# A change to a kernel

A Trainium2 kernel in raw Bass. Each change is traced through the code before it is run; then its result is given, and at the end why.

## The inputs

From the reference program:

~~~python
kernel_name = 'mk_recurrent_d1_jaxref_r4_987214'
_drawn_inputs = setup_inputs
def setup_inputs(seed: int=0):
    np.random.seed(seed)
    _w = jnp.asarray
    def _L0_attn_setup():
        import jax, jax.numpy as jnp
        import numpy as np
        import math
        FACTOR = 1
        key = jax.random.key(seed)
        x = jax.random.normal(key, (8, 128, 1024), dtype=jnp.float32)
        return {'x': x}
    _L0_attn_in = _L0_attn_setup()
    def _L0_ffn_setup():
        import jax, jax.numpy as jnp
        import numpy as np
        LORA_SCALING = 1.0 / 2.0
        def _qlora_linear(x, wq, A, B):
            w = jnp.tile(wq, (1, 4))
            base = x @ w.T
            lora = x @ A.T @ B.T
            return base + lora * LORA_SCALING
        key = jax.random.key(seed)
        ks = jax.random.split(key, 10)
        d, h, r = (1024, 2752, 2)
        return {'x': jax.random.normal(ks[0], (16, 1, d), dtype=jnp.float32), 'w1q': jax.random.normal(ks[1], (h, d // 4), dtype=jnp.float32) * 0.02, 'a1': jax.random.normal(ks[2], (r, d), dtype=jnp.float32) * 0.02, 'b1': jax.random.normal(ks[3], (h, r), dtype=jnp.float32) * 0.02, 'w3q': jax.random.normal(ks[4], (h, d // 4), dtype=jnp.float32) * 0.02, 'a3': jax.random.normal(ks[5], (r, d), dtype=jnp.float32) * 0.02, 'b3': jax.random.normal(ks[6], (h, r), dtype=jnp.float32) * 0.02, 'w2q': jax.random.normal(ks[7], (d, h // 4), dtype=jnp.float32) * 0.02, 'a2': jax.random.normal(ks[8], (r, h), dtype=jnp.float32) * 0.02, 'b2': jax.random.normal(ks[9], (d, r), dtype=jnp.float32) * 0.02}
    _L0_ffn_in = _L0_ffn_setup()
    _d = {'L0_attn_x': _L0_attn_in['x'], 'L0_ffn_w1q': _L0_ffn_in['w1q'], 'L0_ffn_a1': _L0_ffn_in['a1'], 'L0_ffn_b1': _L0_ffn_in['b1'], 'L0_ffn_w3q': _L0_ffn_in['w3q'], 'L0_ffn_a3': _L0_ffn_in['a3'], 'L0_ffn_b3': _L0_ffn_in['b3'], 'L0_ffn_w2q': _L0_ffn_in['w2q'], 'L0_ffn_a2': _L0_ffn_in['a2'], 'L0_ffn_b2': _L0_ffn_in['b2']}
    _x0 = _d['L0_attn_x']
    _d['L0_attn_x'] = jax.random.normal(jax.random.fold_in(jax.random.key(seed), 1), (2, 2048, 1024), dtype=_x0.dtype)
    del _x0
    return _d
def setup_inputs(seed=0):
    import zlib
    import numpy as np
    out = dict(_drawn_inputs(seed))
    spreads = {}
    factors = {'L0_ffn_a1': 8.0,
     'L0_ffn_b1': 8.0,
     'L0_ffn_a3': 8.0,
     'L0_ffn_b3': 8.0,
     'L0_ffn_a2': 8.0,
     'L0_ffn_b2': 8.0}
    for name, (base, spread) in spreads.items():
        noise = np.random.default_rng([zlib.crc32(name.encode()), seed]).standard_normal(out[name].shape)
        drawn = base * np.exp(spread * noise) if base else spread * noise
        out[name] = jnp.asarray(drawn.astype(out[name].dtype))
    for name, factor in factors.items():
        out[name] = (out[name] * factor).astype(out[name].dtype)
    return out
~~~

## The kernel

This version passes the check below. Parts that the changes do not touch are left out, as marked.

~~~python
import numpy as np
from contextlib import ExitStack
import concourse.bass as bass
from concourse import mybir
F32, F32R, F16 = mybir.dt.float32, mybir.dt.float32r, mybir.dt.float16
BF16, I32, U32 = mybir.dt.bfloat16, mybir.dt.int32, mybir.dt.uint32
ACT = mybir.ActivationFunctionType
ALU = mybir.AluOpType
AX_X = mybir.AxisListType.X
RADD = bass.bass_isa.ReduceOp.add
P = 128
L = 1024
TOK = 4096
G = 512
NG = TOK // G
HID = 2752
HQ = HID // 4
HN = HQ // P
TAIL = HQ - HN * P
NP_ = 4 * HN + 2
W2 = 2 * TAIL
DQ = L // 4
EPS = 1e-5
TOPK = 6
NH = 6
ZB = (NP_ + 3) // 4
HALF = L // 2
N_LAG = HALF + 1
NF = 128
FREQS = 0xd572de56c7995422a316d99c91a36e97d54268dafbedb20d2a38062f384e642b
GAP = 112.0
R_SCALE = 8.0
# ... lines 33 to 35 left out
ROUND = 1.5 * 2.0 ** 23
BLOCK = (0, 6, 12, 18, NP_)
NB = len(BLOCK) - 1
def pair_rows(p):
    return P if p < 4 * HN else W2
def pair_col(p):
    return p * P if p < 4 * HN else 4 * HN * P + (p - 4 * HN) * W2
def hidden_order():
    o = [j * HQ + n * P + np.arange(P) for n in range(HN) for j in range(4)]
    o += [j * HQ + HN * P + np.arange(TAIL) for j in range(4)]
    return np.concatenate(o)
# ... lines 47 to 50 left out
    def table(fn, a, b):
        return fn(w * ((a[:, None] * b[None, :]) % L)).reshape(-1, P, len(b)).transpose(1, 0, 2)
# ... lines 53 to 62 left out
def build(nc, d):
    x_d = d["x"].rearrange("(n p) c -> n p c", p=P)
    out_d = d["out"].rearrange("(n p) c -> n p c", p=P)
    with ExitStack() as ctx:
        place = [1152]
        def sb(name, shape, dt, at=None):
            size = int(np.prod(shape[1:])) * (2 if dt in (F16, BF16) else 4)
            offset = place[0] if at is None else at
            if at is None:
                place[0] += (size + 31) // 32 * 32
            return nc.alloc_sbuf_tensor_at(name, shape, dt, offset=offset)
        def sem(name):
            return ctx.enter_context(nc.semaphore(name))
# ... lines 76 to 78 left out
        w2_h = sb("w2_h", [P, HN + 1, L], F32R)
        w2l_at = place[0]
        w2_l = sb("w2_l", [P, HN + 1, L], F32R)
# ... lines 82 to 157 left out
        def block_cols(b):
            return pair_col(BLOCK[b]), pair_col(NP_ - 1) + W2 if b == NB - 1 else pair_col(BLOCK[b + 1])
        def raw_block(b):
            lo, hi = block_cols(b)
            return sb(f"raw_w{b}", [P, 2, 2, hi - lo], F32, at=(w2l_at, w2h_at)[b // 2] + 12288 * (b % 2))
        raw_w = [raw_block(b) for b in range(NB)]
        raw_w2 = sb("raw_w2", [P, HN + 1, L], F32, at=w2l_at)
        raw_b = sb("raw_b", [P, NP_ // 2, P], F32, at=bst_at)
        a_raw = sb("a_raw", [4, L], F32, at=o_at)
# ... lines 167 to 174 left out
        def slot(name, k, rows=P):
            return sb(name, [rows, G], F32, at=h_at + 4 * G * k)
        zq = [slot("zq0", 4, 6), slot("zq1", 5, 6), slot("zq2", 0, 6)]
        z2f = slot("z2f", 1, 6)
# ... lines 179 to 182 left out
        def psum(name, shape, dt=F32):
            return ctx.enter_context(nc.psum_tensor(name, shape, dt))
        gb = [psum(f"g{i}", [P, 512]) for i in range(3)]
        ub = [psum(f"u{i}", [P, 512]) for i in range(3)]
        zb = psum("zb", [P, 512])
        mb = psum("mb", [P, 512])
        DN = (1, 2, 0, 2)
        x_banks = [gb[0], ub[0], gb[1], ub[1], gb[2], ub[2], mb, zb]
        XA, XD = (6, 0, 2, 4), (7, 1, 3, 5)
        c_loaded, a_loaded, b_loaded, i_loaded = sem("c_loaded"), sem("a_loaded"), sem("b_loaded"), sem("i_loaded")
        w_loaded = [sem(f"w_loaded{b}") for b in range(NB)]
        w2_loaded = sem("w2_loaded")
        x_loaded = [sem("x0_loaded"), sem("x1_loaded")]
        xr_loaded = [sem("xr0_loaded"), sem("xr1_loaded")]
        ft_loaded, xt_loaded = sem("ft_loaded"), sem("xt_loaded")
        stored = [sem("stored0"), sem("stored1")]
        abc_loaded, a_ready, a_done = sem("abc_loaded"), sem("a_ready"), sem("a_done")
        x_ready, xa_done, xd_done = sem("x_ready"), sem("xa_done"), sem("xd_done")
        z0_ready, z0_high, hl2_done = sem("z0_ready"), sem("z0_high"), sem("hl2_done")
        wsum_done, wtop_ready, wtop_done = sem("wsum_done"), sem("wtop_ready"), sem("wtop_done")
        wall_ready, wscl_done = sem("wall_ready"), sem("wscl_done")
        wh_done, wl_done, w2h_done, w2l_done = sem("wh_done"), sem("wl_done"), sem("w2h_done"), sem("w2l_done")
        b_hi_done, b_sc_done, b_done = sem("b_hi_done"), sem("b_sc_done"), sem("b_done")
        a2_done, zeroed = sem("a2_done"), sem("zeroed")
        stats_done, dev_done, normed = sem("stats_done"), sem("dev_done"), sem("normed")
        diff_done, ab_done, sum_done, hl_done = sem("diff_done"), sem("ab_done"), sem("sum_done"), sem("hl_done")
        z_done, zs_done, zt_ready, zst_done = sem("z_done"), sem("zs_done"), sem("zt_ready"), sem("zst_done")
        c_ready, sq_done, i_ready, gap_done = sem("c_ready"), sem("sq_done"), sem("i_ready"), sem("gap_done")
        rest_done, rall_done = sem("rest_done"), sem("rall_done")
        g_ready, u_ready, sil_done, mult_done = sem("g_ready"), sem("u_ready"), sem("sil_done"), sem("mult_done")
        acc_done, hfh_done, hfl_done = sem("acc_done"), sem("hfh_done"), sem("hfl_done")
        z2_done, zq_done, zsum_done = sem("z2_done"), sem("zq_done"), sem("zsum_done")
        zh2_done, z2_read = sem("zh2_done"), sem("z2_read")
        dn_ready, dn_read, final_done = sem("dn_ready"), sem("dn_read"), sem("final_done")
        def at_pair(i, p):
            return i * NP_ + p + 1
        def at_tile(i, q, per=1, n=1):
            return i * 4 * per + q * per + n
        def at_group(i, per, n):
            return i * per + n
        STATS_AT, NORM_AT = (0, 4, 9, 14), (1, 6, 11, 16)
        Z_AT = {2 + 5 * q + r: (q, r) for q in range(4) for r in range(4)}
        C_AT, I_AT = (5, 9), (11, 15)
        def front_buf(i, q):
            if i == 0 and q >= 2:
                return xrs[q - 2], xr_loaded[q - 2], 16
            return xfs[q % 2], x_loaded[q % 2], 16 * (2 * i + q // 2 if i else 1)
        def normal_buf(i, q):
            return (xn, xfs[1], xrs[0], xrs[1])[q] if i == 0 else xn
        def at_sum(i, q, k):
            return 3 * q + k if i == 0 else 6 + 12 * (i - 1) + 3 * q + k
        def at_z(i, q, r=0):
            return 16 * (i - 1) + 4 * q + r
        LOW_AT = {5 * b + k - 4: (b, k) for b in range(1, NB) for k in range(5)}
        HIGH_AT = {0: 1, 4: 2, 9: 3}
        W2_AT = {16: 0, 18: 1, 20: 2}
        block = ctx.enter_context(nc.Block())
        @block.sync
        def _(sp):
            def front_read(q):
                sp.wait_ge(x_ready, 8)
                if q < 2:
                    sp.wait_ge(sum_done, at_sum(0, q, 1))
                else:
                    sp.wait_ge(hl2_done, q - 1)
                sp.wait_ge(diff_done, at_tile(0, q))
            def front_load(i, q):
                buf, loaded, _n = front_buf(i, q)
                if i == 1 and q == 0:
                    sp.wait_ge(normed, 1)
                elif i == 1 and q == 1:
                    front_read(1)
                elif i:
                    sp.wait_ge(normed, at_tile(i, q - 2) if q >= 2 else at_tile(i - 1, q + 2))
                sp.dma_start(buf[:], x_d[i * 4 + q]).then_inc(loaded, 16)
            def again_load(i, q):
                if q >= 2:
                    sp.wait_ge(final_done, at_tile(i, q - 2))
                elif i:
                    sp.wait_ge(final_done, at_tile(i - 1, q + 2))
                else:
                    front_read(q + 2)
                sp.dma_start(xrs[q % 2][:], x_d[i * 4 + q]).then_inc(xr_loaded[q % 2], 16)
            def ft_load(i, q):
                if q == 0 and i:
                    sp.wait_ge(c_ready, at_group(i - 1, 2, 2))
                sp.wait_ge(ab_done, at_tile(i, q, 3, 3))
                sp.dma_start_transpose(ft[:, :, q * P:(q + 1) * P], ab[:]).then_inc(ft_loaded, 16)
            def xt_load(i, q):
                if q == 0 and i:
                    sp.wait_ge(u_ready, at_pair(i - 1, NP_ - 1))
                if i:
                    sp.wait_ge(hl_done, at_tile(i, q) - 2)
                elif q < 2:
                    sp.wait_ge(hl_done, q + 1)
                else:
                    sp.wait_ge(hl2_done, q - 1)
                sp.dma_start_transpose(xt[:, :, q * P:(q + 1) * P], hl[:, q, :]).then_inc(xt_loaded, 16)
            def store(i, q):
                sp.wait_ge(final_done, at_tile(i, q))
                sp.dma_start(out_d[i * 4 + q], ob[q % 2][:]).then_inc(stored[q % 2], 16)
# ... lines 284 to 287 left out
            def block_load(b):
                lo, hi = block_cols(b)
                for m, name in enumerate(("w1t", "w3t")):
                    sp.dma_start(raw_w[b][:, m], d[name][:, :, lo:hi]).then_inc(w_loaded[b], 16)
# ... lines 292 to 310 left out
            front_load(1, 1)
            sp.wait_ge(wl_done, 8)
            sp.dma_start(raw_w2[:], d["w2t"]).then_inc(w2_loaded, 16)
            for i in range(NG):
                again_load(i, 0)
# ... lines 316 to 336 left out
        def _(pool):
            tt, cp = nc.gpsimd.tensor_tensor, nc.gpsimd.tensor_copy
            def spread(i, q):
                n = i * 4 + q
                pool.wait_ge(stats_done, n + 1)
                tt(ve[:, q:q + 1], mv[:, q, 1:2], three[:, 0:1], ALU.add).then_inc(dev_done, 1)
                tt(nm[:, q:q + 1], mv[:, q, 0:1], three[:, 2:3], ALU.mult)
                pool.wait_ge(dev_done, 3 * n + 1)
                tt(rs[:, q:q + 1], ve[:, q:q + 1], three[:, 1:2], ALU.pow).then_inc(dev_done, 1)
                pool.wait_ge(dev_done, 3 * n + 2)
                tt(nm[:, q:q + 1], nm[:, q:q + 1], rs[:, q:q + 1], ALU.mult).then_inc(dev_done, 1)
            def differences(i, q):
                n, x = i * 4 + q, normal_buf(i, q)
                pool.wait_ge(normed, n + 1)
                if i == 0:
                    pool.wait_ge(hl_done, 2)
                    if q:
                        pool.wait_ge(ab_done, 3 * n)
                tt(yh[:], x[:, 0:HALF], x[:, HALF:L], ALU.subtract).then_inc(diff_done, 1)
                if n:
                    pool.wait_ge(ft_loaded, 16 * n)
                pool.wait_ge(diff_done, n + 1)
                tt(ab[:, 1:DQ], yh[:, 1:DQ], yh[:, HALF - 1:DQ:-1], ALU.subtract).then_inc(ab_done, 1)
                tt(ab[:, DQ + 1:HALF], yh[:, 1:DQ], yh[:, HALF - 1:DQ:-1], ALU.add).then_inc(ab_done, 1)
                cp(ab[:, 0:DQ + 1:DQ], yh[:, 0:DQ + 1:DQ]).then_inc(ab_done, 1)
            def sums(i, q):
                n, x = i * 4 + q, normal_buf(i, q)
                pool.wait_ge(normed, n + 1)
                if i:
                    pool.wait_ge(ab_done, 3 * n + 3)
                tt(yh[:], x[:, 0:HALF], x[:, HALF:L], ALU.add).then_inc(sum_done, 1)
                pool.wait_ge(sum_done, at_sum(i, q, 1))
                tt(xq[:], yh[:, 0:DQ], yh[:, DQ:HALF], ALU.add).then_inc(sum_done, 1)
                if i and q == 0:
                    pool.wait_ge(xt_loaded, 16 * 4 * i)
                pool.wait_ge(sum_done, at_sum(i, q, 2))
                cp(hl[:, q, 0:DQ], xq[:]).then_inc(sum_done, 1)
                pool.wait_ge(sum_done, at_sum(i, q, 3))
                tt(hl[:, q, DQ:HALF], xq[:], hl[:, q, 0:DQ], ALU.subtract).then_inc(hl_done, 1)
            for n, value in enumerate((EPS, -0.5, -1.0)):
                nc.gpsimd.memset(three[:, n:n + 1], value).then_inc(zeroed, 1)
            nc.gpsimd.memset(ones[:], 1.0).then_inc(zeroed, 1)
            pool.wait_ge(zeroed, 4)
            for q in range(4):
                spread(0, q)
            sums(0, 0)
            sums(0, 1)
            nc.gpsimd.memset(zs[:], 0.0).then_inc(zeroed, 1)
            for q in range(4):
                differences(0, q)
            pool.wait_ge(c_loaded, 16 * 3)
            for u in range(3):
                cp(a2st[:, :, 2 * u:2 * u + 2], raw_a2[:]).then_inc(a2_done, 1)
            for i in range(NG):
                if i + 1 < NG:
                    for q in range(4):
                        spread(i + 1, q)
                        differences(i + 1, q)
                        sums(i + 1, q)
                pool.wait_ge(rest_done, i + 1)
                nc.gpsimd.partition_all_reduce(rest_all[:], rest[:], P, RADD).then_inc(rall_done, 1)
        @block.scalar
        def _(act):
            def A(out, in_, f=ACT.Identity, **kw):
                return nc.scalar.activation(out, in_, f, **kw)
            def normalise(i, q):
                n = i * 4 + q
                act.wait_ge(dev_done, 3 * n + 3)
                if i:
                    if i == 1 and q == 0:
                        act.wait_ge(x_ready, 8)
                        act.wait_ge(sum_done, at_sum(0, 0, 1))
                        act.wait_ge(diff_done, 1)
                    else:
                        act.wait_ge(z_done, at_z(i, q))
                        act.wait_ge(sum_done, at_sum(i, q, -2))
                A(normal_buf(i, q)[:], front_buf(i, q)[0][:], scale=rs[:, q:q + 1], bias=nm[:, q:q + 1]).then_inc(normed, 1)
            def z_copy(i):
                act.wait_ge(zt_ready, i)
                A(zst[:], mb[:], ACT.Copy).then_inc(zst_done, 1)
            def square(i, c):
                act.wait_ge(c_ready, at_group(i, 2, c + 1))
                A(sq[:, c, :], mb[:], ACT.Square, scale=1.0 / R_SCALE).then_inc(sq_done, 1)
            def gate(i, p):
                n = pair_rows(p)
                act.wait_ge(g_ready, at_pair(i, p))
                if p >= 2:
                    act.wait_ge(mult_done, at_pair(i, p - 2))
                A(sil[0:n, p % 2, :], gb[p % 3][0:n, :], ACT.Silu, scale=winv[0:n, 2 * (p // 6):2 * (p // 6) + 1]).then_inc(sil_done, 1)
            def folded_high(i, n):
                rows = P if n < HN else W2
                act.wait_ge(acc_done, at_group(i, HN + 1, n + 1))
                A(hf_h[0:rows, n, :], acc[0:rows, n % 2, :], ACT.Copy).then_inc(hfh_done, 1)
            def z2_copies(i):
                act.wait_ge(z2_done, at_group(i, ZB, ZB))
                for k in range(3):
                    A(zq[k][:], zb[32 * k + 32:32 * k + 38, :], ACT.Copy, scale=0.5).then_inc(zq_done, 1)
                act.wait_ge(zsum_done, at_group(i, 3, 3))
                A(zh2[:], z2f[:], ACT.Copy).then_inc(zh2_done, 1)
            def down(i, q):
                if i or q:
                    act.wait_ge(final_done, at_tile(i, q - 1))
                for half, bank in enumerate((gb[DN[q]], ub[DN[q]])):
                    act.wait_ge(dn_ready, at_tile(i, q, 2, half + 1))
                    A(gg[:, 512 * half:512 * half + 512], bank[:], ACT.Silu).then_inc(dn_read, 1)
            def w_bound(b):
                lo, hi = block_cols(b)
                act.wait_ge(w_loaded[b], 32)
                for m in range(2):
                    if b or m:
                        act.wait_ge(wsum_done, 2 * b + m)
                    A(w_abs[:, :, 0:hi - lo], raw_w[b][:, m], ACT.Abs,
                      accum_out=wsum[:, 2 * b + m:2 * b + m + 1]).then_inc(wsum_done, 1)
            def w_high(b):
                lo, hi = block_cols(b)
                act.wait_ge(wscl_done, min(b, 1) + 1)
                for m in range(2):
                    A(wt_h[m][:, :, lo:hi], raw_w[b][:, m],
                      scale=wscl[:, 2 * b + m:2 * b + m + 1]).then_inc(wh_done, 1)
            def b_high(b):
                lo, hi = BLOCK[b] // 2, BLOCK[b + 1] // 2
                act.wait_ge(b_sc_done, b + 1)
                if b:
                    act.wait_ge(b_done, b)
                else:
                    act.wait_ge(a_ready, 1)
                A(b_hi[:, 0:hi - lo, :], raw_b[:, lo:hi, :], ACT.Copy).then_inc(b_hi_done, 1)
            def w2_high(n):
                act.wait_ge(w2_loaded, 16)
                act.wait_ge(wl_done, 16)
                A(w2_h[:, n, :], raw_w2[:, n, :], ACT.Copy).then_inc(w2h_done, 1)
            for q in range(4):
                normalise(0, q)
            w_bound(0)
            for n, k in enumerate(XA):
                act.wait_ge(x_ready, k + 1)
                A(xT[:, k, :], x_banks[k][:], ACT.Copy).then_inc(xa_done, 1)
            w_high(0)
            b_high(0)
            for b in range(1, NB):
                w_bound(b)
            act.wait_ge(z0_ready, 1)
            A(z_hi[:], mb[:], ACT.Copy).then_inc(z0_high, 1)
            for i in range(NG):
                last = i + 1 == NG
                for p in range(NP_):
                    gate(i, p)
                    if i == 0 and p in HIGH_AT:
                        w_high(HIGH_AT[p])
                    if i == 0 and p in LOW_AT and LOW_AT[p][1] == 3:
                        b_high(LOW_AT[p][0])
                    if i == 0 and p == 15:
                        for n in range(HN + 1):
                            w2_high(n)
                    if p in C_AT:
                        square(i, C_AT.index(p))
                    if not last and p in NORM_AT:
                        normalise(i + 1, NORM_AT.index(p))
                    if p % 4 == 1 and p > 1:
                        folded_high(i, p // 4 - 1)
                folded_high(i, HN)
                z2_copies(i)
                if not last:
                    z_copy(i + 1)
                for q in range(4):
                    down(i, q)
        @block.vector
        def _(dve):
            tt, ts, stt = nc.vector.tensor_tensor, nc.vector.tensor_scalar, nc.vector.scalar_tensor_tensor
            drain, copy = nc.vector.drain, nc.vector.tensor_copy
            def stats(i, q):
                buf, loaded, n = front_buf(i, q)
                dve.wait_ge(loaded, n)
                if i or q:
                    dve.wait_ge(stats_done, at_tile(i, q - 1))
                nc.vector.bn_stats(bn[:, 0:6], buf[:, 0:512])
                nc.vector.bn_stats(bn[:, 6:12], buf[:, 512:1024])
                drain()
                nc.vector.bn_aggr(mv[:, q, :], bn[:]).then_inc(stats_done, 1)
            def current(i):
                dve.wait_ge(normed, at_tile(i, 3))
                if i:
                    dve.wait_ge(final_done, at_tile(i - 1, 3))
                copy(c_rs[:], rs[:])
                copy(c_mean[:], mv[:, :, 0])
            def project(i, q, r):
                if r == 0:
                    dve.wait_ge(normed, at_tile(i, q))
                if i == 1 and q == r == 0:
                    dve.wait_ge(abc_loaded, 16)
                    dve.wait_ge(hl2_done, 2)
                else:
                    dve.wait_ge(z_done, at_z(i, q, r))
                nc.vector.tensor_tensor_reduce(junk[:], normal_buf(i, q)[:], abc[:, r, :], 1.0, 0.0, ALU.mult, ALU.add,
                                               zt[:, q, r:r + 1]).then_inc(z_done, 1)
            def z_split():
                drain()
                copy(zh[:], zt[:])
                drain()
                tt(zl[:], zt[:], zh[:].bitcast(F32), ALU.subtract)
                drain()
                hi = zh[:].bitcast(F32)
                for s in range(4):
                    copy(zs[:, :, 32 * s:32 * s + 4], hi)
                    copy(zs[:, :, 32 * s + 4:32 * s + 8], hi)
                    o = copy(zs[:, :, 32 * s + 8:32 * s + 12], zl[:])
                o.then_inc(zs_done, 1)
            def lag_gap(i, k):
                dve.wait_ge(i_ready, at_group(i, 2, k + 1))
                r = mb[:].rearrange("p (q t) -> p q t", q=2)
                nc.vector.tensor_reduce(rm[:, 2 * k:2 * k + 2], r[:, :, 1:DQ], AX_X, ALU.max,
                                        apply_absolute_value=True)
                drain()
                tt(gp[:, 2 * k:2 * k + 2], r[:, :, 0], rm[:, 2 * k:2 * k + 2], ALU.subtract).then_inc(gap_done, 1)
                if k:
                    drain()
                    ts(rm[:], gp[:], GAP * R_SCALE, None, ALU.is_gt)
                    drain()
                    nc.vector.tensor_reduce(gp[:, 0:1], rm[:], AX_X, ALU.add)
                    drain()
                    ts(rest[:], gp[:, 0:1], -1.0, 4.0, ALU.mult, ALU.add).then_inc(rest_done, 1)
            def product(i, p):
                n = pair_rows(p)
                dve.wait_ge(sil_done, at_pair(i, p))
                if p >= NH:
                    dve.wait_ge(z2_done, at_group(i, ZB, (p - NH) // 4 + 1))
                dve.wait_ge(u_ready, at_pair(i, p))
                stt(out=h[0:n, p % NH, :], in0=ub[p % 3][0:n, :], scalar=winv[0:n, 2 * (p // 6) + 1:2 * (p // 6) + 2], in1=sil[0:n, p % 2, :],
                    op0=ALU.mult, op1=ALU.mult).then_inc(mult_done, 1)
            def add_chunk(i, p):
                j, n, rows, b = p % 4, p // 4, pair_rows(p), p // 4 % 2
                if j == 0:
                    return
                dve.wait_ge(mult_done, at_pair(i, p))
                a = h[0:rows, (p - 1) % NH, :] if j == 1 else acc[0:rows, b, :]
                if j == 1 and n >= 2:
                    dve.wait_ge(hfl_done, at_group(i, HN + 1, n - 1))
                o = tt(acc[0:rows, b, :], a, h[0:rows, p % NH, :], ALU.add)
                if j == 3 or p == NP_ - 1:
                    o.then_inc(acc_done, 1)
                else:
                    drain()
            def folded_low(i, n):
                rows = P if n < HN else W2
                dve.wait_ge(hfh_done, at_group(i, HN + 1, n + 1))
                tt(hf_l[0:rows, n, :], acc[0:rows, n % 2, :], hf_h[0:rows, n, :].bitcast(F32),
                   ALU.subtract).then_inc(hfl_done, 1)
            def z2_stack(i):
                for k in range(3):
                    dve.wait_ge(zq_done, at_group(i, 3, k + 1))
                    if k == 0:
                        stt(out=z2f[:], in0=zb[0:6, :], scalar=0.5, in1=zq[0][:],
                            op0=ALU.mult, op1=ALU.add).then_inc(zsum_done, 1)
                    else:
                        dve.wait_ge(zsum_done, at_group(i, 3, k))
                        tt(z2f[:], z2f[:], zq[k][:], ALU.add).then_inc(zsum_done, 1)
                dve.wait_ge(zh2_done, i + 1)
                stt(out=hf_h[96:102, HN, :], in0=zh2[:].bitcast(F32), scalar=low[0:6, 2:3], in1=z2f[:],
                    op0=ALU.mult, op1=ALU.add).then_inc(z2_read, 1)
# ... lines 596 to 614 left out
            def exponentials():
# ... lines 616 to 627 left out
                for c in (1.0 / 5040, 1.0 / 720, 1.0 / 120, 1.0 / 24, 1.0 / 6, 0.5, 1.0, 1.0):
                    tt(ex[:, k], ex[:, k], dv[:, k], ALU.mult)
                    drain()
                    ts(ex[:, k], ex[:, k], c, None, ALU.add)
# ... lines 632 to 635 left out
                drain()
                tt(ex[:, k], ex[:, k], e2[:, k].bitcast(F32), ALU.mult)
                drain()
                nc.vector.tensor_reduce(den[:], ex[:, k], AX_X, ALU.add)
                drain()
                nc.vector.reciprocal(den[:], den[:])
                drain()
                ts(wk[:, k], ex[:, k], den[:, 0:1], None, ALU.mult)
            def aggregate(agg):
                copy(delay[:], i8[:])
                nc.vector.memset(agg[:], 0.0)
                drain()
                with dve.Fori(0, TOPK):
# ... lines 649 to 674 left out
            def final(i, q, flag):
# ... lines 676 to 678 left out
                if i or q >= 2:
                    dve.wait_ge(stored[q % 2], 16 * (2 * i + q // 2))
                stt(out=o[:], in0=x[:], scalar=c_mean[:, q:q + 1], in1=gg[:], op0=ALU.subtract, op1=ALU.mult)
                drain()
                with dve.If(flag > 0):
                    correlate(q, x)
                    exponentials()
                    aggregate(o)
                    tt(o[:], o[:], gg[:], ALU.mult)
                    drain()
                stt(out=o[:], in0=o[:], scalar=c_rs[:, q:q + 1], in1=x[:], op0=ALU.mult,
                    op1=ALU.add).then_inc(final_done, 1)
            def w_tops(first, count):
                dve.wait_ge(wtop_ready, min(first, 1) + 1)
                nc.vector.tensor_reduce(wtop[0:count], zb[0:count, 0:P], AX_X, ALU.max)
                drain()
                ts(wdiag[0:count, 0:count], ident[0:count, 0:count], wtop[0:count, 0:1], None,
                   ALU.mult).then_inc(wtop_done, 1)
            def w_scale(first, count):
                s = slice(first, first + count)
                dve.wait_ge(wall_ready, min(first, 1) + 1)
                ts(wall[:, s], zb[:, P:P + count], 1e-30, None, ALU.max)
                drain()
# ... lines 702 to 704 left out
                drain()
                nc.vector.reciprocal(wscl[:, s], winv[:, s])
                drain()
                for strip in range(4):
                    rows = slice(32 * strip, 32 * strip + 32)
                    o = ts(bscl[rows, first // 2:(first + count) // 2],
                           wscl[rows, first + strip % 2:first + count:2], 0.5, None, ALU.mult)
                o.then_inc(wscl_done, 1)
            def w_low(b, m, k):
                lo, hi = block_cols(b)
                dve.wait_ge(wh_done, 2 * b + m + 1)
                stt(out=wt_l[m][:, k, lo:hi], in0=raw_w[b][:, m, k, :], scalar=wscl[:, 2 * b + m:2 * b + m + 1],
                    in1=wt_h[m][:, k, lo:hi], op0=ALU.mult, op1=ALU.subtract).then_inc(wl_done, 1)
            def b_scale(b):
                rows = slice(BLOCK[b] // 2, BLOCK[b + 1] // 2)
                if b == 0:
                    dve.wait_ge(b_loaded, 16 * 9)
                dve.wait_ge(wscl_done, min(b, 1) + 1)
                ts(raw_b[:, rows, :], raw_b[:, rows, :], bscl[:, b:b + 1], None, ALU.mult).then_inc(b_sc_done, 1)
            def b_split(b):
                lo, hi = BLOCK[b] // 2, BLOCK[b + 1] // 2
                dve.wait_ge(b_hi_done, b + 1)
                stt(out=bst[:, lo:hi, :], in0=b_hi[:, 0:hi - lo, :].bitcast(F32), scalar=low[:, 1:2],
                    in1=raw_b[:, lo:hi, :], op0=ALU.mult, op1=ALU.add).then_inc(b_done, 1)
            def w2_low(n):
                dve.wait_ge(w2h_done, n + 1)
                if n < HN:
                    tt(w2_l[:, n, :], raw_w2[:, n, :], w2_h[:, n, :].bitcast(F32), ALU.subtract).then_inc(w2l_done, 1)
                    return
                tt(w2_l[0:96, n, :], raw_w2[0:96, n, :], w2_h[0:96, n, :].bitcast(F32), ALU.subtract)
                stt(out=w2_h[96:P, HN, :], in0=w2_h[96:P, HN, :].bitcast(F32), scalar=low[96:P, 3:4],
                    in1=raw_w2[96:P, HN, :], op0=ALU.mult, op1=ALU.add)
                drain()
                nc.vector.memset(w2_l[96:P, HN, :].bitcast(F32), 0.0).then_inc(w2l_done, 1)
            def quarters(q):
                x, n = normal_buf(0, q), q - 2
                dve.wait_ge(normed, q + 1)
                if n:
                    dve.wait_ge(hl2_done, n)
                else:
                    dve.wait_ge(a_ready, 1)
                tt(yh2[:], x[:, 0:HALF], x[:, HALF:L], ALU.add)
                drain()
                tt(xq2[:], yh2[:, 0:DQ], yh2[:, DQ:HALF], ALU.add)
                drain()
                copy(hl[:, q, 0:DQ], xq2[:])
                drain()
                tt(hl[:, q, DQ:HALF], xq2[:], hl[:, q, 0:DQ], ALU.subtract).then_inc(hl2_done, 1)
            def x_copy(k):
                dve.wait_ge(x_ready, k + 1)
                copy(xT[:, k, :], x_banks[k][:]).then_inc(xd_done, 1)
            nc.vector.memset(aT[:], 0.0)
            drain()
            dve.wait_ge(a_ready, 1)
# ... lines 759 to 779 left out
            stt(out=zst[:], in0=z_hi[:].bitcast(F32), scalar=low[:, 0:1], in1=mb[:], op0=ALU.mult,
                op1=ALU.add).then_inc(zst_done, 1)
            nc.vector.memset(hf_h[96:P, HN, :].bitcast(F32), 0.0)
            nc.vector.memset(hf_l[96:P, HN, :].bitcast(F32), 0.0)
            w_tops(2, 6)
            w_scale(2, 6)
            dve.wait_ge(zeroed, 5)
            for i in range(NG):
                last = i + 1 == NG
                current(i)
                for p in range(NP_):
                    if not last and p in STATS_AT:
                        stats(i + 1, STATS_AT.index(p))
                    product(i, p)
                    if p:
                        add_chunk(i, p - 1)
                    if i == 0 and p in LOW_AT:
                        b, k = LOW_AT[p]
                        if k == 0:
                            b_scale(b)
                        if k < 4:
                            w_low(b, k // 2, k % 2)
                        else:
                            b_split(b)
                    if i == 0 and p in W2_AT:
                        w2_low(W2_AT[p])
                    if not last and p in Z_AT:
                        project(i + 1, *Z_AT[p])
                    if p - 1 in I_AT:
                        lag_gap(i, I_AT.index(p - 1))
                    if p % 4 == 2 and p > 2:
                        folded_low(i, p // 4 - 1)
                add_chunk(i, NP_ - 1)
                folded_low(i, HN - 1)
                if not last:
                    z_split()
                folded_low(i, HN)
                if i == 0:
                    for n in range(len(W2_AT), HN + 1):
                        w2_low(n)
                z2_stack(i)
                dve.wait_ge(rall_done, i + 1)
                ts(some[:], rest_all[:], 0.0, None, ALU.is_gt)
                drain()
                flag = dve.value_load(some[0:1, 0:1])
                for q in range(4):
                    final(i, q, flag)
        @block.tensor
        def _(pe):
            mm = nc.tensor.matmul
            def three(a, b):
                return [(a[0], b[0]), (a[0], b[1]), (a[1], b[0])]
            def chain(bank, m, p, opens, closes):
                c, n = pair_col(p), pair_rows(p)
                terms = [t for k in range(2) for t in three((wt_h[m][:, k, c:c + n], wt_l[m][:, k, c:c + n]),
                                                            (xt[:, k, :], xt[:, 2 + k, :]))]
                for t, (a, x) in enumerate(terms):
                    o = mm(bank[0:n, :], a, x, start=opens and t == 0, stop=closes and t == len(terms) - 1)
                return o
            def bank_free(i, p):
                if p >= 3:
                    pe.wait_ge(mult_done, at_pair(i, p - 3))
                elif i and p != 1:
                    pe.wait_ge(dn_read, at_tile(i - 1, 2 if p == 0 else 3, 2, 2))
            def lora(i, p):
                if p == 1:
                    pe.wait_ge(zst_done, i + 1)
                if i == 0 and p - 1 in BLOCK:
                    pe.wait_ge(b_done, BLOCK.index(p - 1) + 1)
                for s in range(4):
                    k = p - 1 + s // 2
                    n = pair_rows(k)
                    o = mm((gb, ub)[s % 2][k % 3][0:n, :], bst[32 * s:32 * s + 32, p // 2, 0:n],
                           zst[32 * s:32 * s + 32, :], start=s >= 2, stop=s < 2)
                    if s < 2:
                        o.then_inc((g_ready, u_ready)[s], 1)
            def up(i, p):
                bank_free(i, p)
                if i == 0 and p in BLOCK:
                    pe.wait_ge(wl_done, 4 * (BLOCK.index(p) + 1))
                if p % 2 == 0:
                    chain(gb[p % 3], 0, p, True, False)
                    chain(ub[p % 3], 1, p, True, False)
                else:
                    lora(i, p)
                    chain(gb[p % 3], 0, p, False, True).then_inc(g_ready, 1)
                    chain(ub[p % 3], 1, p, False, True).then_inc(u_ready, 1)
            def odd_power(i, c):
                if c == 0:
                    pe.wait_ge(ft_loaded, 16 * 4 * (i + 1))
                else:
                    pe.wait_ge(sq_done, at_group(i, 2, c))
                for k in range(2):
                    t = 2 * c + k
                    o = mm(mb[:], fwd[:, t, :], ft[:, t, :], start=k == 0, stop=k == 1)
                o.then_inc(c_ready, 1)
            def lags(i, k):
                if k:
                    pe.wait_ge(gap_done, at_group(i, 2, 1))
                else:
                    pe.wait_ge(sq_done, at_group(i, 2, 2))
                for j in range(2):
                    t = slice((2 * k + j) * P, (2 * k + j + 1) * P)
                    for c in range(2):
                        o = mm(mb[:, DQ * j:DQ * j + DQ], sq[:, c, t], inv[:, 0, :], start=c == 0, stop=c == 1)
                o.then_inc(i_ready, 1)
            def z_across(i):
                pe.wait_ge(zs_done, i)
                if i:
                    pe.wait_ge(gap_done, at_group(i - 1, 2, 2))
                for q in range(4):
                    o = nc.tensor.transpose(mb[:, q * P:(q + 1) * P], zs[:, q, :], ident[:])
                o.then_inc(zt_ready, 1)
            def z2(i, n):
                pairs = range(4 * n, min(4 * n + 4, NP_))
                if n == 0:
                    if i:
                        pe.wait_ge(z2_read, i)
                    else:
                        pe.wait_ge(a2_done, 3)
                        pe.wait_ge(wscl_done, 2)
                pe.wait_ge(mult_done, at_pair(i, pairs[-1]))
                for p in pairs:
                    c, rows = 32 * (p % 4), pair_rows(p)
                    o = mm(zb[c:c + 6, :], a2st[0:rows, p, :], h[0:rows, p % NH, :], start=n == 0, stop=p + 4 >= NP_)
                o.then_inc(z2_done, 1)
            def down(i, q, ns):
                t = slice(q * P, (q + 1) * P)
                banks = ((gb[DN[q]], 0), (ub[DN[q]], 512))
                if ns[0] == 0:
                    if q < 3:
                        pe.wait_ge(mult_done, at_pair(i, NP_ - 3 + q))
                    else:
                        pe.wait_ge(dn_read, at_tile(i, 1, 2, 2))
                for n in ns:
                    last = n == HN
                    if q == 0:
                        pe.wait_ge(hfl_done, at_group(i, HN + 1, n + 1))
                        if last:
                            pe.wait_ge(z2_read, i + 1)
                        if i == 0:
                            pe.wait_ge(w2l_done, n + 1)
                    for bank, c in banks:
                        mm(bank[:], hf_h[:, n, t], w2_h[:, n, c:c + 512], start=n == 0, stop=False)
                    for bank, c in banks:
                        mm(bank[:], hf_h[:, n, t], w2_l[:, n, c:c + 512], start=False, stop=False)
                    for bank, c in banks:
                        o = mm(bank[:], hf_l[:, n, t], w2_h[:, n, c:c + 512], start=False, stop=last)
                        if last:
                            o.then_inc(dn_ready, 1)
            pe.wait_ge(a_loaded, 16)
            pe.wait_ge(i_loaded, 16)
            for k in range(8):
                o = nc.tensor.transpose(mb[:, 4 * k:4 * k + 4], a_raw[:, k * P:(k + 1) * P], ident[0:4, 0:4])
            o.then_inc(a_ready, 1)
            for q in range(4):
                pe.wait_ge(normed, q + 1)
                if q == 0:
                    pe.wait_ge(a_done, 1)
                for k in range(8):
# ... lines 940 to 944 left out
            def w_tops(first, count):
                pe.wait_ge(wsum_done, first + count)
                if first:
                    pe.wait_ge(wscl_done, 1)
                else:
                    pe.wait_ge(xd_done, 1)
                nc.tensor.transpose(zb[0:count, 0:P], wsum[:, first:first + count], ident[:]).then_inc(wtop_ready, 1)
            def w_tops_across(first, count):
                pe.wait_ge(wtop_done, min(first, 1) + 1)
                mm(zb[:, P:P + count], ones[0:count, :], wdiag[0:count, 0:count], start=True,
                   stop=True).then_inc(wall_ready, 1)
# ... lines 956 to 961 left out
            for i in range(NG):
                last = i + 1 == NG
                pe.wait_ge(xt_loaded, 16 * 4 * (i + 1))
                for p in range(NP_):
                    up(i, p)
                    if i == 0 and p == 0:
                        w_tops(2, 6)
                    if i == 0 and p == 1:
                        w_tops_across(2, 6)
                    if p % 4 == 1 and 4 < p < NP_ - 1:
                        z2(i, p // 4 - 1)
                    if p in C_AT:
# ... lines 974 to 981 left out
                down(i, 1, range(0, HN))
                if not last:
                    z_across(i + 1)
                down(i, 0, range(HN, HN + 1))
# ... lines 986 to 988 left out
def kernel(**inputs):
# ... lines 990 to 993 left out
    def transposed(w):
        return np.ascontiguousarray(w[order].T.reshape(2, P, HID).transpose(1, 0, 2))
    def by_pair(rows):
        out = np.zeros((NP_, P, rows.shape[0]), rows.dtype)
        for p in range(NP_):
            c, n = pair_col(p), pair_rows(p)
            out[p, :n] = rows[:, order[c:c + n]].T
        return out
    b13 = np.zeros((P, 6, 2, P), g["b1"].dtype)
    for m, b in enumerate((g["b1"], g["b3"])):
# ... lines 1004 to 1019 left out
    dram = {k: nc.dram_tensor(f"in_{k}", v.shape, mybir.dt.from_np(v.dtype), kind="ExternalInput").ap()
            for k, v in arrays.items()}
    dram["out"] = nc.dram_tensor("out_x", (TOK, L), F32, kind="ExternalOutput").ap()
# ... lines 1023 to 1026 left out
~~~

## The check

Each version is built for the chip and then run in the instruction-level simulator with its race detector on. The run must end, and the outputs must be finite and agree with the reference within bounds. A version can fail by a data race, a semaphore race, a deadlock, NaN or inf, wrong values, a read of memory that it has not written, or a refusal by the build. The simulator fills memory that was never written with NaN and refuses most reads of bytes that still belong to an earlier tile.

## Change 1, to the kernel above

~~~diff
--- before.py
+++ after.py
@@ -202,6 +202,7 @@
         wsum_done, wtop_ready, wtop_done = sem("wsum_done"), sem("wtop_ready"), sem("wtop_done")
         wall_ready, wscl_done = sem("wall_ready"), sem("wscl_done")
         wh_done, wl_done, w2h_done, w2l_done = sem("wh_done"), sem("wl_done"), sem("w2h_done"), sem("w2l_done")
+        w2t_done = sem("w2t_done")
         b_hi_done, b_sc_done, b_done = sem("b_hi_done"), sem("b_sc_done"), sem("b_done")
         a2_done, zeroed = sem("a2_done"), sem("zeroed")
         stats_done, dev_done, normed = sem("stats_done"), sem("dev_done"), sem("normed")
@@ -235,7 +236,7 @@
             return 16 * (i - 1) + 4 * q + r
         LOW_AT = {5 * b + k - 4: (b, k) for b in range(1, NB) for k in range(5)}
         HIGH_AT = {0: 1, 4: 2, 9: 3}
-        W2_AT = {16: 0, 18: 1, 20: 2}
+        W2_AT = {12: 0, 13: 1, 14: 2, 16: 3, 17: 4, 18: 5}
         block = ctx.enter_context(nc.Block())
         @block.sync
         def _(sp):
@@ -373,6 +374,9 @@
                 cp(hl[:, q, 0:DQ], xq[:]).then_inc(sum_done, 1)
                 pool.wait_ge(sum_done, at_sum(i, q, 3))
                 tt(hl[:, q, DQ:HALF], xq[:], hl[:, q, 0:DQ], ALU.subtract).then_inc(hl_done, 1)
+            def w2_low(n):
+                pool.wait_ge(w2h_done, n + 1)
+                tt(w2_l[:, n, :], raw_w2[:, n, :], w2_h[:, n, :].bitcast(F32), ALU.subtract).then_inc(w2l_done, 1)
             for n, value in enumerate((EPS, -0.5, -1.0)):
                 nc.gpsimd.memset(three[:, n:n + 1], value).then_inc(zeroed, 1)
             nc.gpsimd.memset(ones[:], 1.0).then_inc(zeroed, 1)
@@ -393,6 +397,9 @@
                         spread(i + 1, q)
                         differences(i + 1, q)
                         sums(i + 1, q)
+                        if i == 0 and q >= 2:
+                            for n in range(3 * q - 6, min(3 * q - 3, HN)):
+                                w2_low(n)
                 pool.wait_ge(rest_done, i + 1)
                 nc.gpsimd.partition_all_reduce(rest_all[:], rest[:], P, RADD).then_inc(rall_done, 1)
         @block.scalar
@@ -463,7 +470,7 @@
                 A(b_hi[:, 0:hi - lo, :], raw_b[:, lo:hi, :], ACT.Copy).then_inc(b_hi_done, 1)
             def w2_high(n):
                 act.wait_ge(w2_loaded, 16)
-                act.wait_ge(wl_done, 16)
+                act.wait_ge(wl_done, 12 if n < 3 else 16)
                 A(w2_h[:, n, :], raw_w2[:, n, :], ACT.Copy).then_inc(w2h_done, 1)
             for q in range(4):
                 normalise(0, q)
@@ -485,9 +492,8 @@
                         w_high(HIGH_AT[p])
                     if i == 0 and p in LOW_AT and LOW_AT[p][1] == 3:
                         b_high(LOW_AT[p][0])
-                    if i == 0 and p == 15:
-                        for n in range(HN + 1):
-                            w2_high(n)
+                    if i == 0 and p in W2_AT:
+                        w2_high(W2_AT[p])
                     if p in C_AT:
                         square(i, C_AT.index(p))
                     if not last and p in NORM_AT:
@@ -726,16 +732,14 @@
                 dve.wait_ge(b_hi_done, b + 1)
                 stt(out=bst[:, lo:hi, :], in0=b_hi[:, 0:hi - lo, :].bitcast(F32), scalar=low[:, 1:2],
                     in1=raw_b[:, lo:hi, :], op0=ALU.mult, op1=ALU.add).then_inc(b_done, 1)
-            def w2_low(n):
+            def w2_tail():
+                n = HN
                 dve.wait_ge(w2h_done, n + 1)
-                if n < HN:
-                    tt(w2_l[:, n, :], raw_w2[:, n, :], w2_h[:, n, :].bitcast(F32), ALU.subtract).then_inc(w2l_done, 1)
-                    return
                 tt(w2_l[0:96, n, :], raw_w2[0:96, n, :], w2_h[0:96, n, :].bitcast(F32), ALU.subtract)
                 stt(out=w2_h[96:P, HN, :], in0=w2_h[96:P, HN, :].bitcast(F32), scalar=low[96:P, 3:4],
                     in1=raw_w2[96:P, HN, :], op0=ALU.mult, op1=ALU.add)
                 drain()
-                nc.vector.memset(w2_l[96:P, HN, :].bitcast(F32), 0.0).then_inc(w2l_done, 1)
+                nc.vector.memset(w2_l[96:P, HN, :].bitcast(F32), 0.0).then_inc(w2t_done, 1)
             def quarters(q):
                 x, n = normal_buf(0, q), q - 2
                 dve.wait_ge(normed, q + 1)
@@ -801,8 +805,6 @@
                             w_low(b, k // 2, k % 2)
                         else:
                             b_split(b)
-                    if i == 0 and p in W2_AT:
-                        w2_low(W2_AT[p])
                     if not last and p in Z_AT:
                         project(i + 1, *Z_AT[p])
                     if p - 1 in I_AT:
@@ -815,8 +817,7 @@
                     z_split()
                 folded_low(i, HN)
                 if i == 0:
-                    for n in range(len(W2_AT), HN + 1):
-                        w2_low(n)
+                    w2_tail()
                 z2_stack(i)
                 dve.wait_ge(rall_done, i + 1)
                 ts(some[:], rest_all[:], 0.0, None, ALU.is_gt)
@@ -918,7 +919,10 @@
                         if last:
                             pe.wait_ge(z2_read, i + 1)
                         if i == 0:
-                            pe.wait_ge(w2l_done, n + 1)
+                            if last:
+                                pe.wait_ge(w2t_done, 1)
+                            else:
+                                pe.wait_ge(w2l_done, n + 1)
                     for bank, c in banks:
                         mm(bank[:], hf_h[:, n, t], w2_h[:, n, c:c + 512], start=n == 0, stop=False)
                     for bank, c in banks:
~~~

### Trace

1. The hunks, in order.
   - A new semaphore, `w2t_done`.
   - `W2_AT` becomes `{12: 0, 13: 1, 14: 2, 16: 3, 17: 4, 18: 5}`.
   - A Pool `w2_low(n)` reads `raw_w2` and `w2_h`, writes `w2_l` and increments `w2l_done`.
   - Pool calls it for i == 0 and q >= 2.
   - ScalarE `w2_high` waits for `wl_done` 12 for n < 3 and 16 otherwise.
   - ScalarE issues `w2_high` by `W2_AT` instead of all six at p == 15.
   - VectorE keeps only `w2_tail` (chunk HN), which increments `w2t_done`.
   - VectorE's call in the p loop goes, and its post-loop calls become `w2_tail()`.
   - TensorE `down(0, 0, ...)` waits for `w2t_done` 1 on the last chunk and `w2l_done` n+1 on the others.

2. Sizes. HQ = 688, HN = 5, TAIL = 48, W2 = 96 and NP_ = 22, so `w2_h`, `w2_l` and `raw_w2` have six chunks of 4096 bytes per partition. `W2_AT` names chunks 0 to 5, each once. The Pool range `range(3 * q - 6, min(3 * q - 3, HN))` gives 0,1,2 at q = 2 and 3,4 at q = 3. `w2_tail` takes chunk 5. Every chunk is covered once.

3. Does `w2_high(0..2)` at p = 12 to 14 overwrite live raw weights? `raw_w[2]` sits at `w2h_at` and `raw_w[3]` at `w2h_at + 12288`. Block 2 has 768 columns: 2*2*768*4 = 12288 bytes. Chunks 0 to 2 of `w2_h` are bytes 0 to 12287, exactly block 2. Block 3 has 2*128 + 2*96 = 448 columns, 7168 bytes, ending at 19456, under chunks 3 and 4. VectorE increments `wl_done` four times a block, in block order. `LOW_AT` puts block 2 at p = 6..9 and block 3 at p = 11..14. A count of 12 therefore means that all four `w_low(2, ...)` have completed. Chunk 3 waits for 16, when block 3 has been read too.

4. The other readers of `raw_w[2]` are ScalarE's `w_bound(2)` and `w_high(2)`, earlier on the same strict FIFO. Each `w_low` waits for `wh_done` of its half, so a count of 12 also implies that those reads have completed. Whether another buffer shares those bytes lies in left-out lines.

5. Source data: `raw_w2` overlays `w2_l` and `raw_w[0]`, `raw_w[1]`. SP loads it after `wl_done` 8, unchanged. ScalarE waits for `w2_loaded` 16 before every `w2_high`. Pool waits for `w2h_done` n+1, so the DMA is ordered before its read through ScalarE. ScalarE is the only incrementer and goes in order 0 to 5, so count n+1 names chunk n.

6. Pool `tt(w2_l[:, n, :], raw_w2[:, n, :], w2_h[:, n, :].bitcast(F32), ALU.subtract)`: all operands are SBUF, none is PSUM, and each has 128 partitions by 1024 elements. Output and first input are the same bytes element for element, as they were on VectorE. The Trainium skill (GPSIMD Engine Reference) warns that Q7 cores are not ordered across partitions between consecutive Pool instructions. Here each core reads partitions that Pool did not write earlier; `w2_h` comes from ScalarE and `raw_w2` from DMA, both behind the semaphore. The float32r output type is new for a Pool instruction in the printed lines. The same arithmetic wrote that type on VectorE; the Trainium skill does not say that Pool is excluded from it. A small risk of refusal or different rounding stays.

7. Can Pool's wait for `w2h_done` 3 close a cycle? It comes after `sums(1, 2)` and before `spread(1, 3)`. ScalarE provides 3 at p = 14. Before that it needs:
   - `normalise(1, 2)` at p = 11: `dev_done` 21, `z_done` 8 (from `project(1, 1, 3)` at p = 10), and `sum_done` at_sum(1, 2, -2) = 10, the first op of `sums(1, 1)`. All are before the Pool wait.
   - `gate(0, 14)`: `g_ready` and `mult_done` 13, from TensorE and VectorE. VectorE at p = 12 does `lag_gap(0, 0)`, fed by `sq_done` 2 from ScalarE p = 9.
   - `b_high(3)` at p = 14, before `w2_high(2)`: `b_sc_done` 4 from VectorE p = 11.
   - `wl_done` 12 from VectorE p = 9.
   - `w2_loaded`: SP after `front_load(1, 1)`, which needs `diff_done` 2 and sums of tile 0 only.

   None needs `spread(1, 3)`.

8. The next link: ScalarE p = 16 does `w2_high(3)`, then `normalise(1, 3)`. The first waits for `wl_done` 16 from VectorE p = 14, whose `stats(1, 3)` needs the load behind `normed` 6. The second waits for `dev_done` 24, from `spread(1, 3)`, which Pool reaches once `w2h_done` is 3. It also waits for `z_done` 12 (VectorE p = 15) and `sum_done` 13, the first op of `sums(1, 2)`, before the Pool stall. VectorE p = 15 runs `b_split(3)` on `b_hi_done` 4, given at ScalarE p = 14. The chain runs forward.

9. Pool's `w2_low(3)` and `w2_low(4)` follow `differences(1, 3)` and `sums(1, 3)`. Those need `normed` 8 (ScalarE p = 16) and `ft_loaded` 112, the transpose of tile (1, 2). Could SP sit before that transpose on something that only `down(0, 0)` allows? Part of SP's order is left out. In the kernel before the change, `final(0, *)` needed `rall_done` 1, which Pool gave only after `differences(1, 3)`. The transpose therefore precedes any wait for `final_done` past zero. The other late wait is `u_ready` 22 in `xt_load(1, 0)`. TensorE's `down(0, 0)` starts on `mult_done` 20 with banks `gb[1]`, `ub[1]`, and would have to run ahead of `up(0, 21)` to matter; the printed loop issues `up` first at each p, and the printed downs come after the loop. The exact place of the first `down` is in lines 974 to 981. No printed line closes a cycle.

10. TensorE's reads. `down(0, 0)` waits for `w2l_done` n+1 for chunks 0 to 4. Pool is now the only incrementer, in chunk order; each wait brings ScalarE's `w2_h` chunk with it through `w2h_done`. Pool consecutive ops could finish on different cores at different times, but the wait is on the instruction's semaphore, which needs all eight cores. For chunk 5, `w2t_done` 1 comes from the final memset of `w2_tail`, behind `drain()`, which covers the subtraction into `w2_l[0:96]` and the `stt` into `w2_h[96:P]`. Later q tiles on TensorE follow in issue order behind these waits.

11. `w2_tail` itself waits for `w2h_done` 6, from ScalarE p = 18, and up to there ScalarE never waits for it. It runs after `folded_low(0, HN)` as before. `n = HN` is set in the function, so all names resolve. Its 0.0 memset of rows 96 to 127 and the `stt` reading `raw_w2[96:P]` keep their drain. Pool never touches chunk 5, so the two engines write disjoint bytes of `w2_l`.

12. Removed waits: VectorE loses `w2h_done` waits at p = 16, 18 and 20. Its neighbours there, `product` and `project`, carry their own `sil_done`, `u_ready`, `z2_done` and `normed`/`z_done` waits. ScalarE loses the `wl_done` 16 wait at p = 15; neighbouring `gate` and `folded_high` wait for `mult_done` and `acc_done`.

13. Weighing: the riskiest new access is ScalarE's write of `w2_h` chunks 0 to 2 over `raw_w[2]` while block 3 is still being split. It is closed by `act.wait_ge(wl_done, 12 if n < 3 else 16)` and the exact 12288-byte boundary. Next come Pool's stall ahead of `spread(1, 3)`, which closes forward, and the float32r output on Pool. The forecast is a pass.

Verdict before the run: it passes the check (chance of passing: 86 in 100).

### Result

The version passed the check. It also gave the right result on a Trainium2 chip.

## Why change 1 passed

A near version deadlocked:

~~~text
DeadlockException: Deadlock detected!
simulate(): machine quiescent with 42 timeline(s) still parked — deadlock:
  core 0 I-10459: parked on SemWait { wait: SyncWait { sync_type: semaphore, id: 161, ant_name: Some("mult_done"), wait_mode: sem_ge_imm, wait_value: Some(12), wait_reg: None }, receive_overhead_ns: 29 }
  core 0 I-1391: parked on SemWait { wait: SyncWait { sync_type: semaphore, id: 132, ant_name: Some("wl_done"), wait_mode: sem_ge_imm, wait_value: Some(16), wait_reg: None }, receive_overhead_ns: 8 }
~~~

From that version to this one:

~~~diff
--- before.py
+++ after.py
@@ -237,5 +237,5 @@
         LOW_AT = {5 * b + k - 4: (b, k) for b in range(1, NB) for k in range(5)}
         HIGH_AT = {0: 1, 4: 2, 9: 3}
-        W2_AT = {p: p - 10 for p in range(10, 10 + HN + 1)}
+        W2_AT = {12: 0, 13: 1, 14: 2, 16: 3, 17: 4, 18: 5}
         block = ctx.enter_context(nc.Block())
         @block.sync
@@ -471,5 +471,5 @@
             def w2_high(n):
                 act.wait_ge(w2_loaded, 16)
-                act.wait_ge(wl_done, 16)
+                act.wait_ge(wl_done, 12 if n < 3 else 16)
                 A(w2_h[:, n, :], raw_w2[:, n, :], ACT.Copy).then_inc(w2h_done, 1)
             for q in range(4):
~~~

The easiest place to break was a cycle between ScalarE and VectorE. VectorE produces `wl_done` as it walks the pairs, and each `product(0, p)` needs `sil_done` from ScalarE's `gate(0, p)`. So a ScalarE wait at pair p may only ask for counts that VectorE can reach with gates up to p.

`LOW_AT` puts block 3's four `w_low` calls at p = 11 to 14, so `wl_done` is 12 after p = 9 and 16 only after p = 14. The line `act.wait_ge(wl_done, 12 if n < 3 else 16)` asks for 12 at p = 12 to 14 and for 16 at p = 16 to 18, both already reachable.

The near version ran `w2_high(0)` at p = 10 with a wait for 16. VectorE could finish product 10, leaving `mult_done` at 11 and `wl_done` at 12, then needed `gate(0, 11)`. The message shows ScalarE's end, the wait for `wl_done` 16, and a wait for `mult_done` 12 that hangs on the same cycle, likely TensorE's `z2(0, 2)`; VectorE's own wait, for `sil_done` 12 by the code, is not among the lines shown. Asking for 16 at p = 12 would close the same cycle (not run).

The lower count is sound for the data: block 2 fills 12288 bytes, exactly chunks 0 to 2 of `w2_h`. The rule comes from the code, the deadlock from the message.

The trace in hindsight. Steps 7 and 8 decided it: they tie count 12 to VectorE p = 9 and count 16 to p = 14, before ScalarE's p = 12 and p = 16, and step 3 shows that count 12 frees enough bytes. One detail of step 7 is false: `front_load(1, 1)` does not need sums of tile 0 only, since `front_read(1)` waits for `sum_done` 4, the first op of `sums(0, 1)`, and for `x_ready` 8. Both come before the pair loop's waits, so the step's conclusion stands. Steps 3 and 4 rest on left-out lines for what else shares `w2_h`'s bytes, and step 9 for SP's order and the place of the first `down`. The passed run settles these for this build and simulation, and also step 6's doubt about a float32r output on Pool; the chip run gave the right result too.

To carry over. When a wait moves earlier in one engine's loop, find the trip at which the other engine reaches that count, and check that this trip needs nothing the waiting engine issues later; when the count is lowered, recount which bytes it has freed.
